# A change to a kernel

A Trainium2 kernel in raw Bass. Each change is traced through the code before it is run; then its result is given, and at the end why.

## The inputs

From the reference program:

~~~python
kernel_name = 'mk_xattn_ffn_d1_seqx_r4_4ab581'
~~~

The reference program's inputs, by name, type and shape:

~~~text
x: float32 [64, 128, 256]
ctx_1024: float32 [64, 128, 256]
L0_xattn_Wq: float32 [256, 256]
L0_xattn_bq: float32 [256]
L0_xattn_Wk: float32 [256, 256]
L0_xattn_bk: float32 [256]
L0_xattn_Wv: float32 [256, 256]
L0_xattn_bv: float32 [256]
L0_ffn_Wg: float32 [16, 256]
L0_ffn_W1: float32 [16, 256, 256]
L0_ffn_b1: float32 [16, 256]
L0_ffn_W2: float32 [16, 256, 256]
L0_ffn_b2: float32 [16, 256]
L0_ffn_W3: float32 [16, 256, 256]
L0_ffn_b3: float32 [16, 256]
~~~

## The kernel

This version passes the check below. Parts that the changes do not touch are left out, as marked.

~~~python
from contextlib import ExitStack
import concourse.bass as bass
from concourse import mybir
F32 = mybir.dt.float32
F16 = mybir.dt.float16
I32 = mybir.dt.int32
ALU = mybir.AluOpType
ACT = mybir.ActivationFunctionType
AX_X = mybir.AxisListType.X
P = 128
GB = 4
TB = 2
WS = 32.0
EPS = 1e-5
TOPK, NGRP, TOPG, ROUTE_SCALE = 4, 4, 2, 2.5
NOWHERE = 40000.0
SENTINEL = 9.0
STAGES = 4
def xattn_moe_kernel(nc, x, ctxT, wqkv, qk_bias, bv, wgT, wexpT, b13, b2, out):
    B, S, D = x.shape
    NE = b2.shape[0]
    DC = D // P
    T = B * S
    NB = T // P
    NG = NB // GB
    GT = GB * P
    EG = NE // NGRP
    W13 = 2 * D
    WE = DC * W13 + DC * D
    TR = TB * P
    NT = T * TOPK // TR + NE
    REG = T + TR
    ROW = 2 * D + 4 * NE
    W_AT, TO_AT = D, D + NE
    SCORE_SCALE = 1.0 / (float(D) ** 0.5)
    assert S == P and DC == 2 and NG % 2 == 0 and NG >= 2 * STAGES and NE == NG and NT % 2 == 0 and NE == 16
    x_rows = x.rearrange("(g b) s d -> g s b d", b=GB)
    rows_dram = nc.dram_tensor("expert_rows", [NE * REG + TR, ROW // 2], I32).ap()
    x2_dram = nc.dram_tensor("x2_rows", [T, D], F32).ap()
    y_dram = nc.dram_tensor("y_rows", [T * TOPK, D], F32).ap()
    x2_rows = x2_dram.rearrange("(g b s) d -> g s b d", b=GB, s=P)
    with ExitStack() as stack:
        def sb(name, shape, dt=F32):
            return stack.enter_context(nc.sbuf_tensor(name, shape, dt))
        def sem(name):
            return stack.enter_context(nc.semaphore(name))
        banks = [stack.enter_context(nc.psum_tensor(f"bank{i}", [P, 512], F32)) for i in range(8)]
# ... lines 48 to 52 left out
        ps_xt = banks[0:2]
# ... lines 54 to 57 left out
        before = sb("before", [P, P], F16)
        ones16 = sb("ones16", [P, P], F16)
        half = sb("half", [P, GB])
# ... lines 61 to 77 left out
        cin = sb("cin", [P, 2, DC, GT])
        xn = sb("xn", [P, GB, D])
        stat = sb("stat", [P, GB, 6])
        mv = sb("mv", [P, GB, 4])
        veps = sb("veps", [P, GB])
        rstd = sb("rstd", [P, GB])
        stat2 = sb("stat2", [P, GB, 6])
        mv2 = sb("mv2", [P, GB, 4])
        veps2 = sb("veps2", [P, GB])
        rstd2 = sb("rstd2", [P, GB])
        cT = sb("cT", [P, 2, DC, GT], F16)
        xT = sb("xT", [P, 2, DC, GT], F16)
        qT = sb("qT", [P, 2, DC, GT])
        kv = sb("kv", [P, 2, 2, DC * GT])
# ... lines 92 to 146 left out
        wt = sb("wt", [P, 2, TB, 2])
        y_to = sb("y_to", [P, 2, TB], I32)
        xt = cin[:, 1].rearrange("p c t -> p (c t)").bitcast(F16).rearrange("p (q h c t) -> p q h c t", q=2, h=2, c=DC)
# ... lines 150 to 154 left out
        CB = 2
        NC = NB // CB
# ... lines 157 to 161 left out
        small_in = sem("small_in")
        const_ok, setup_ok, w_ok = sem("const_ok"), sem("setup_ok"), sem("w_ok")
        b2_ok, b2_scaled = sem("b2_ok"), sem("b2_scaled")
        x_in, c_in, e_in = ([sem(f"{n}{k}") for k in range(2)] for n in ("x_in", "c_in", "e_in"))
        x2_out, rows_out = ([sem(f"{n}{k}") for k in range(2)] for n in ("x2_out", "rows_out"))
        stat_ok, mv_ok, veps_ok, rstd_ok = sem("stat_ok"), sem("mv_ok"), sem("veps_ok"), sem("rstd_ok")
        xn_ok = sem("xn_ok")
        c_hi, c_lo, x_turned, x_hi, x_lo = sem("c_hi"), sem("c_lo"), sem("x_turned"), sem("x_hi"), sem("x_lo")
        k_done, k_ok, v_done, v_ok, q_done, q_ok = sem("k_done"), sem("k_ok"), sem("v_done"), sem("v_ok"), sem("q_done"), sem("q_ok")
        e_hi, e_lo = sem("e_hi"), sem("e_lo")
        score_done, smax_ok, nmax_ok, prob_ok = sem("score_done"), sem("smax_ok"), sem("nmax_ok"), sem("prob_ok")
        rinv_ok, p_turned, p_ok, att_done, x2_ok = sem("rinv_ok"), sem("p_turned"), sem("p_ok"), sem("att_done"), sem("x2_ok")
        stat2_ok, mv2_ok, veps2_ok, rstd2_ok = sem("stat2_ok"), sem("mv2_ok"), sem("veps2_ok"), sem("rstd2_ok")
        x2n_ok, row_hi, row_lo = sem("x2n_ok"), sem("row_hi"), sem("row_lo")
# ... lines 176 to 179 left out
        wt_ok = sem("wt_ok")
        t_turned, xt_ok, h_done, silu_ok, hid_ok = sem("t_turned"), sem("xt_ok"), sem("h_done"), sem("silu_ok"), sem("hid_ok")
        h_hi, h_lo, y_done, ysum_ok, yw_ok, to_ok = sem("h_hi"), sem("h_lo"), sem("y_done"), sem("ysum_ok"), sem("yw_ok"), sem("to_ok")
# ... lines 183 to 187 left out
        SEL_AT, READ_AT, ROUTE_OPS = 18, 30, 33
        def wait(eng, s, value):
            if isinstance(value, int) and value <= 0:
                return
            eng.wait_ge(s, value)
        def arrived(eng, sems, g, par, per=16):
            eng.wait_ge(sems[par], per * (g // 2 + 1) if isinstance(g, int) else (per // 2) * (g - par) + per)
        def settled(eng, sems, g, par, per=16):
            if isinstance(g, int):
                wait(eng, sems[par], per * (g // 2))
            else:
                eng.wait_ge(sems[par], (per // 2) * (g - par))
        def pipeline(eng, step):
            def run(t, odd):
                def at(s, f):
                    if not isinstance(t, int) or 0 <= t - s < NG:
                        f(t - s, (odd + s) % 2)
                step(at)
            for t in range(STAGES):
                run(t, t % 2)
            with eng.Fori(STAGES // 2, NG // 2) as i:
                run(2 * i, 0)
                run(2 * i + 1, 1)
            for t in range(NG, NG + STAGES - 1):
                run(t, t % 2)
        def tiles(eng, first, body, last=None):
            for j in range(first):
                body(j, j % 2)
            with eng.Fori(first // 2, NT // 2) as i:
                body(2 * i, 0)
                body(2 * i + 1, 1)
        block = stack.enter_context(nc.Block())
        @block.sync
        def _(sp):
# ... lines 222 to 227 left out
            def load(g, par):
                wait(sp, c_lo, DC * (g - 1))
                sp.dma_start(cin[:, par], ctxT[g]).then_inc(c_in[par], 16)
                wait(sp, x2_ok, GB * (g - 1))
                sp.dma_start(xin[:, par], x_rows[g]).then_inc(x_in[par], 16)
                wait(sp, e_lo, g - 1)
                sp.dma_start(stage[:, par], wexpT[g]).then_inc(e_in[par], 16)
                if isinstance(g, int) and g == 1:
                    sp.wait_ge(setup_ok, 1)
                    for b in range(TB):
                        sp.dma_start(rows_dram[NE * REG + b * P:NE * REG + (b + 1) * P, :], pad_row[:, :].bitcast(I32)).then_inc(spare_in, 16)
            def store(g, par):
                sp.wait_ge(x2_ok, GB * (g + 1))
                sp.dma_start(x2_rows[g], x2[:, par]).then_inc(x2_out[par], 16)
            def step(at):
                at(0, load)
                at(1, store)
# ... lines 245 to 256 left out
            def load_tile(j, par):
                row = sp.value_load(tile_row[0:1, bass.ds(j, 1)], min_val=0, max_val=NE * REG)
                wait(sp, t_turned, j - 1)
                wait(sp, wt_ok, j - 1)
                sp.dma_start(rows_i[:, par, 0:TB], rows_dram[bass.ds(row, TR), :].rearrange("(b p) w -> p b w", p=P)).then_inc(t_in[par], 16)
            tiles(sp, 2, load_tile)
            def load_sum(n, par):
                if isinstance(n, int) and n == 0:
                    for k in range(2):
                        sp.wait_ge(y_out[k], 16 * TB * NT // 2)
                wait(sp, part_ok, n - 1)
                sp.dma_start(y4[par].rearrange("p b k d -> p b (k d)"), y_dram[bass.ds(n * (CB * P * TOPK), CB * P * TOPK), :]
                             .rearrange("(b p k) d -> p b (k d)", b=CB, k=TOPK)).then_inc(y_in[par], 16)
                wait(sp, res_ok, n - 1)
                sp.dma_start(x2r[:, par], x2_dram[bass.ds(n * (CB * P), CB * P), :].rearrange("(b p) d -> p b d", p=P)).then_inc(x2_in[par], 16)
# ... lines 272 to 277 left out
        def _(pool):
            n = [0]
            def const(ins):
                n[0] += 1
                ins.then_inc(const_ok, 1)
# ... lines 283 to 302 left out
            const(pool.tensor_scalar(first_row[:, :], first_row[:, :], float(REG), 1.0, ALU.mult, ALU.add))
            pool.wait_ge(const_ok, n[0])
            pool.tensor_copy(ident16[:, :], ident[:, :]).then_inc(setup_ok, 1)
            def carry(k):
                wait(pool, carried, k)
                pool.tensor_tensor(pool_carrier[:, :], half[:, 0:1], half[:, 1:2], ALU.add).then_inc(carried, 1)
            def power(g, par):
                pool.wait_ge(veps_ok, g + 1)
                pool.tensor_tensor(rstd[:, :], veps[:, :], half[:, :], ALU.pow).then_inc(rstd_ok, 1)
            def power2(g, par):
                pool.wait_ge(veps2_ok, g + 1)
                pool.tensor_tensor(rstd2[:, :], veps2[:, :], half[:, :], ALU.pow).then_inc(rstd2_ok, 1)
            def scatter(g, par):
                pool.wait_ge(route, ROUTE_OPS * (g + 1))
                pool.wait_ge(row_lo, g + 1)
                carry(g)
                for b in range(GB):
                    for k in range(TOPK):
                        pool.indirect_dma_start(rows_dram, bass.IndirectOffsetOnAxis(ap=row_at[:, par, b, k:k + 1], axis=0),
                                                rows_i[:, par, b], None).then_inc(rows_out[par], 16)
            def step(at):
                at(0, power)
                at(2, power2)
                at(3, scatter)
            pipeline(pool, step)
            pool.wait_ge(pad_ok, 1)
            for e in range(NE):
                for b in range(TB):
                    pool.indirect_dma_start(rows_dram, bass.IndirectOffsetOnAxis(ap=pad_idx[:, e, b:b + 1], axis=0),
                                            pad_row[:, :].bitcast(I32), None).then_inc(pad_in, 16)
            def send(j, par):
                pool.wait_ge(to_ok, j + 1)
                pool.wait_ge(yw_ok, TB * (j + 1))
                carry(j + NG)
                for b in range(TB):
                    pool.indirect_dma_start(y_dram, bass.IndirectOffsetOnAxis(ap=y_to[:, par, b:b + 1], axis=0),
                                            yw[:, par, b], None, bounds_check=T * TOPK - 1, oob_is_err=False).then_inc(y_out[par], 16)
            tiles(pool, 0, send)
            for par in range(2):
                pool.wait_ge(y_out[par], 16 * TB * NT // 2)
        @block.scalar
        def _(act):
            act.wait_ge(small_in, 16 * 5)
            act.mul(whi[:, :, :, :], wraw, WS).then_inc(w_ok, 1)
            act.mul(wg_hi[:, :, :], wg_raw[:, :, :], WS).then_inc(w_ok, 1)
            def split_c(g, par):
                arrived(act, c_in, g, par)
                for c in range(DC):
                    wait(act, v_done, 2 * g)
                    act.copy(cT[:, 0, c], cin[:, par, c]).then_inc(c_hi, 1)
            def split_e(g, par):
                arrived(act, e_in, g, par)
                act.mul(wexp[:, bass.ds(g, 1), 0, :].rearrange("p a w -> p (a w)"), stage[:, par], WS).then_inc(e_hi, 1)
            def split_x(g, par):
                for c in range(DC):
                    act.wait_ge(x_turned, DC * g + c + 1)
                    wait(act, q_done, DC * g)
                    act.copy(xT[:, 0, c], ps_turn[c][:, :]).then_inc(x_hi, 1)
            def projections(g, par):
                for c in range(DC):
                    act.wait_ge(k_done, DC * g + c + 1)
                    wait(act, score_done, g - 1)
                    act.activation(kT[:, par, c], ps_proj[c][:, :], ACT.Identity, bias=qkb[:, 1, c:c + 1], scale=1.0 / WS).then_inc(k_ok, 1)
                for c in range(DC):
                    act.wait_ge(q_done, DC * g + c + 1)
                    act.activation(qT[:, par, c], ps_proj[c][:, :], ACT.Identity, bias=qkb[:, 0, c:c + 1], scale=1.0 / WS).then_inc(q_ok, 1)
            def exponentials(g, par):
                act.wait_ge(nmax_ok, g + 1)
                wait(act, p_turned, g)
                wait(act, rinv_ok, g)
                for b in range(GB):
                    act.activation(prob[:, b], ps_score[:, b * P:(b + 1) * P], ACT.Exp, bias=nmax[:, b:b + 1],
                                   scale=SCORE_SCALE, accum_out=psums[:, b:b + 1]).then_inc(prob_ok, 1)
            def copy_p(g, par):
                act.wait_ge(p_turned, g + 1)
                wait(act, att_done, 2 * g)
                act.copy(pT[:, :, :], ps_prob[:, :].rearrange("p (b q) -> p b q", b=GB)).then_inc(p_ok, 1)
            def row_halves(g, par):
                act.wait_ge(x2n_ok, g + 1)
                settled(act, rows_out, g, par, 16 * GB * TOPK)
                act.copy(rows[:, par, :, 0:D], x2n[:, :, :]).then_inc(row_hi, 1)
            def copy_x2T(g, par):
                for h in range(2):
                    act.wait_ge(x2_turned, 2 * g + h + 1)
                    wait(act, gate_done, g)
                    act.copy(x2T[:, :, :, h * 2 * P:(h + 1) * 2 * P],
                             ps_turn[h][:, :].bitcast(F16).rearrange("p (h c t) -> p h c t", h=2, c=DC)).then_inc(x2T_ok, 1)
            def gate(g, par):
                act.wait_ge(gate_done, g + 1)
                wait(act, route, ROUTE_OPS * (g - 1) + SEL_AT)
                act.activation(gexp[:, :, :], ps_prob[:, 0:GB * NE].rearrange("p (b e) -> p b e", b=GB), ACT.Exp,
                               scale=-1.0 / WS).then_inc(gexp_ok, 1)
            def step(at):
                at(0, split_c)
                at(1, exponentials)
                at(2, row_halves)
                at(0, split_x)
                at(1, copy_p)
                at(2, copy_x2T)
                at(2, gate)
                at(0, split_e)
                at(0, projections)
# ... lines 405 to 407 left out
            act.wait_ge(table_ok, 1)
            def hidden(j, par):
                e = act.value_load(tile_exp[0:1, bass.ds(j, 1)], min_val=0, max_val=NE - 1)
                act.wait_ge(h_done, j + 1)
                wait(act, hid_ok, DC * (j - 1))
                for c in range(DC):
                    act.activation(silu[:, par, c], ps_h1[par][:, c * TR:(c + 1) * TR], ACT.Silu,
                                   bias=b13s[:, 0, c, bass.ds(e, 1)], scale=1.0 / WS).then_inc(silu_ok, 1)
                act.wait_ge(hid_ok, DC * (j + 1))
                wait(act, y_done, j - 1)
                act.copy(hT[:, par, 0], hid[:, par]).then_inc(h_hi, 1)
            def weigh(j, par):
                act.wait_ge(ysum_ok, j + 1)
                settled(act, y_out, j, par, 16 * TB)
                for b in range(TB):
                    act.mul(yw[:, par, b], ysum[:, par, b], wt[:, par, b, 0:1]).then_inc(yw_ok, 1)
# ... lines 424 to 432 left out
            def store(n, par):
                act.wait_ge(res_ok, n + 1)
                act.dma_start(out.rearrange("b s d -> (b s) d")[bass.ds(n * (CB * P), CB * P), :].rearrange("(b p) d -> p b d", p=P),
                              res[:, par]).then_inc(res_out[par], 16)
# ... lines 437 to 442 left out
        def _(dve):
# ... lines 444 to 449 left out
            dve.wait_ge(w_ok, 3)
            dve.tensor_scalar(b13s[:, 1], b13s[:, 1], WS, None, ALU.mult).then_inc(w_ok, 1)
            for lo_, raw_, hi_ in ((wlo, wraw, whi),):
                dve.scalar_tensor_tensor(out=lo_[:, :, :, :].rearrange("p n c f -> p (n c f)"),
                                         in0=raw_.rearrange("p n c f -> p (n c f)"), scalar=WS,
                                         in1=hi_[:, :, :, :].rearrange("p n c f -> p (n c f)"),
                                         op0=ALU.mult, op1=ALU.subtract).then_inc(w_ok, 1)
            dve.scalar_tensor_tensor(out=wg_lo[:, :, :].rearrange("p c e -> p (c e)"), in0=wg_raw[:, :, :].rearrange("p c e -> p (c e)"),
                                     scalar=WS, in1=wg_hi[:, :, :].rearrange("p c e -> p (c e)"),
                                     op0=ALU.mult, op1=ALU.subtract).then_inc(w_ok, 1)
            dve.wait_ge(setup_ok, 1)
            dve.tensor_copy(next_row[:, :], first_row[:, :]).then_inc(w_ok, 1)
            def moments(st, m, veps_, m_ok, v_ok, g):
                dve.tensor_tensor(m[:, :, 1], st[:, :, 1], st[:, :, 4], ALU.subtract).then_inc(m_ok, 1)
                dve.scalar_tensor_tensor(out=m[:, :, 2], in0=st[:, :, 2], scalar=EPS * D, in1=st[:, :, 5],
                                         op0=ALU.add, op1=ALU.add).then_inc(m_ok, 1)
                dve.wait_ge(m_ok, 4 * g + 2)
                dve.scalar_tensor_tensor(out=m[:, :, 0], in0=m[:, :, 1], scalar=0.5, in1=st[:, :, 4],
                                         op0=ALU.mult, op1=ALU.add).then_inc(m_ok, 1)
                dve.scalar_tensor_tensor(out=m[:, :, 3], in0=m[:, :, 1], scalar=0.25, in1=m[:, :, 1],
                                         op0=ALU.mult, op1=ALU.mult).then_inc(m_ok, 1)
                dve.wait_ge(m_ok, 4 * g + 4)
                dve.scalar_tensor_tensor(out=veps_[:, :], in0=m[:, :, 2], scalar=1.0 / D, in1=m[:, :, 3],
                                         op0=ALU.mult, op1=ALU.add).then_inc(v_ok, 1)
            def stats(g, par):
                arrived(dve, x_in, g, par)
                for b in range(GB):
                    dve.bn_stats(stat[:, b], xin[:, par, b]).then_inc(stat_ok, 1)
                dve.wait_ge(stat_ok, GB * (g + 1))
                moments(stat, mv, veps, mv_ok, veps_ok, g)
            def split_c(g, par):
                for c in range(DC):
                    dve.wait_ge(c_hi, DC * g + c + 1)
                    dve.tensor_tensor(cT[:, 1, c], cin[:, par, c], cT[:, 0, c], ALU.subtract).then_inc(c_lo, 1)
            def norm(g, par):
                dve.wait_ge(rstd_ok, g + 1)
                wait(dve, x_turned, DC * g)
                for b in range(GB):
                    last = dve.tensor_scalar(xn[:, b], xin[:, par, b], mv[:, b, 0:1], rstd[:, b:b + 1],
                                             ALU.subtract, ALU.mult)
                last.then_inc(xn_ok, 1)
            def split_x(g, par):
                for c in range(DC):
                    dve.wait_ge(x_hi, DC * g + c + 1)
                    dve.tensor_tensor(xT[:, 1, c], ps_turn[c][:, :], xT[:, 0, c], ALU.subtract).then_inc(x_lo, 1)
            def split_e(g, par):
                dve.wait_ge(e_hi, g + 1)
                dve.scalar_tensor_tensor(out=wexp[:, bass.ds(g, 1), 1, :].rearrange("p a w -> p (a w)"), in0=stage[:, par], scalar=WS,
                                         in1=wexp[:, bass.ds(g, 1), 0, :].rearrange("p a w -> p (a w)"),
                                         op0=ALU.mult, op1=ALU.subtract).then_inc(e_lo, 1)
            def values(g, par):
                for c in range(2):
                    dve.wait_ge(v_done, 2 * g + c + 1)
                    wait(dve, att_done, 2 * (g - 1))
                    dve.scalar_tensor_tensor(out=vv[:, par, 2 * c:2 * c + 2], in0=ps_proj[c][:, :].rearrange("p (b f) -> p b f", b=2),
                                             scalar=1.0 / WS, in1=bv_all[:, :].rearrange("p (a f) -> p a f", a=1).broadcast_to([P, 2, D]),
                                             op0=ALU.mult, op1=ALU.add).then_inc(v_ok, 1)
            def maxima(g, par):
                dve.wait_ge(score_done, g + 1)
                dve.tensor_reduce(smax[:, :], ps_score[:, :].rearrange("p (b k) -> p b k", b=GB), AX_X, ALU.max).then_inc(smax_ok, 1)
                dve.wait_ge(smax_ok, g + 1)
                wait(dve, prob_ok, GB * g)
                dve.tensor_scalar(nmax[:, :], smax[:, :], -SCORE_SCALE, None, ALU.mult).then_inc(nmax_ok, 1)
            def residual(g, par):
                dve.wait_ge(prob_ok, GB * (g + 1))
                dve.reciprocal(rinv[:, :], psums[:, :]).then_inc(rinv_ok, 1)
                dve.wait_ge(rinv_ok, g + 1)
                settled(dve, x2_out, g, par)
                for b in range(GB):
                    dve.wait_ge(att_done, 2 * g + b // 2 + 1)
                    dve.scalar_tensor_tensor(out=x2[:, par, b], in0=ps_att[b // 2][:, (b % 2) * D:(b % 2 + 1) * D],
                                             scalar=rinv[:, b:b + 1], in1=xin[:, par, b],
                                             op0=ALU.mult, op1=ALU.add).then_inc(x2_ok, 1)
            def stats2(g, par):
                dve.wait_ge(x2_ok, GB * (g + 1))
                for b in range(GB):
                    dve.bn_stats(stat2[:, b], x2[:, par, b]).then_inc(stat2_ok, 1)
                dve.wait_ge(stat2_ok, GB * (g + 1))
                moments(stat2, mv2, veps2, mv2_ok, veps2_ok, g)
            def norm2(g, par):
                dve.wait_ge(rstd2_ok, g + 1)
                wait(dve, row_hi, g)
                for b in range(GB):
                    last = dve.tensor_scalar(x2n[:, b], x2[:, par, b], mv2[:, b, 0:1], rstd2[:, b:b + 1],
                                             ALU.subtract, ALU.mult)
                last.then_inc(x2n_ok, 1)
            def row_halves(g, par):
                dve.wait_ge(row_hi, g + 1)
                dve.tensor_tensor(rows[:, par, :, D:2 * D], x2n[:, :, :], rows[:, par, :, 0:D], ALU.subtract).then_inc(row_lo, 1)
            n = [0]
            def seq(ins):
                n[0] += 1
                return ins.then_inc(route, 1)
            def settle(g):
                dve.wait_ge(route, ROUTE_OPS * g + n[0])
            def over(ap, k):
                return ap
# ... lines 547 to 570 left out
                def spread(t):
                    return t[:, :, :].rearrange("p b (g a) -> p b g a", a=1).broadcast_to([P, GB, NGRP, EG])
# ... lines 573 to 609 left out
            def place(g, par):
# ... lines 611 to 622 left out
                settle(g)
                settled(dve, rows_out, g, par, 16 * GB * TOPK)
                seq(dve.tensor_scalar(row_at[:, par], top_key[:, :, 0:TOPK], -1.0, None, ALU.add))
                assert n[0] == ROUTE_OPS, n[0]
            def step(at):
                at(0, stats)
                at(1, maxima)
                at(0, split_c)
                at(2, stats2)
                at(0, norm)
                at(2, norm2)
                at(2, row_halves)
                at(0, split_x)
                at(1, residual)
                at(3, choose)
                at(0, values)
                at(0, split_e)
                at(3, place)
            pipeline(dve, step)
            n[0] = 0
            def tab(ins):
                n[0] += 1
                ins.then_inc(table, 1)
                dve.wait_ge(table, n[0])
            dve.wait_ge(route, ROUTE_OPS * NG)
            dve.tensor_tensor(pad_idx[:, :, :], pad_at[:, :, :], next_row[:, :].rearrange("p (e a) -> p e a", a=1)
                              .broadcast_to([P, NE, TB]), ALU.add).then_inc(pad_ok, 1)
            tab(dve.tensor_tensor(cnt[:, :], next_row[0:1, :], first_row[0:1, :], ALU.subtract))
            tab(dve.tensor_scalar(cnt_i[:, :], cnt[:, :], float(TR - 1), None, ALU.add))
# ... lines 652 to 665 left out
            tab(dve.scalar_tensor_tensor(out=tile_b, in0=tile_r, scalar=float(TR), in1=tile_s, op0=ALU.mult, op1=ALU.add))
            tab(dve.tensor_scalar(tile_row, tile_b, float(NE * REG), None, ALU.min))
            dve.tensor_scalar(tile_exp, tile_e, float(NE - 1), None, ALU.min).then_inc(table_ok, 1)
            dve.wait_ge(table_ok, 1)
            dve.wait_ge(b2_scaled, 1)
            def copy_xt(j, par):
                e = dve.value_load(tile_exp[0:1, bass.ds(j, 1)], min_val=0, max_val=NE - 1)
                arrived(dve, t_in, j, par)
                wait(dve, yw_ok, TB * (j - 1))
                wait(dve, to_ok, j - 1)
                dve.tensor_copy(wt[:, par], tin_f[:, par, :, W_AT:W_AT + 2 * NE].rearrange("p b (s e) -> p b s e", e=NE)
                                [:, :, :, bass.ds(e, 1)].rearrange("p b s a -> p b (s a)")).then_inc(wt_ok, 1)
                dve.wait_ge(t_turned, j + 1)
                wait(dve, h_done, j - 1)
                dve.tensor_copy(xt[:, par], ps_xt[par][:, :].bitcast(F16).rearrange("p (h c t) -> p h c t", h=2, c=DC)).then_inc(xt_ok, 1)
            def hidden(j, par):
                e = dve.value_load(tile_exp[0:1, bass.ds(j, 1)], min_val=0, max_val=NE - 1)
                for c in range(DC):
                    dve.wait_ge(silu_ok, DC * j + c + 1)
                    if c == 0:
                        wait(dve, h_hi, j - 1)
                    dve.scalar_tensor_tensor(out=hid[:, par, c], in0=ps_h3[par][:, c * TR:(c + 1) * TR],
                                             scalar=b13s[:, 1, c, bass.ds(e, 1)], in1=silu[:, par, c],
                                             op0=ALU.add, op1=ALU.mult).then_inc(hid_ok, 1)
            def low(j, par):
                dve.wait_ge(h_hi, j + 1)
                dve.tensor_tensor(hT[:, par, 1], hid[:, par], hT[:, par, 0], ALU.subtract).then_inc(h_lo, 1)
            def results(j, par):
                e = dve.value_load(tile_exp[0:1, bass.ds(j, 1)], min_val=0, max_val=NE - 1)
                dve.wait_ge(y_done, j + 1)
                wait(dve, yw_ok, TB * (j - 1))
                dve.tensor_tensor(ysum[:, par], ps_y[par][:, :].rearrange("p (b d) -> p b d", b=TB),
                                  b2all[:, bass.ds(e, 1), :].broadcast_to([P, TB, D]), ALU.add).then_inc(ysum_ok, 1)
                settled(dve, y_out, j, par, 16 * TB)
                dve.tensor_copy(y_to[:, par], wt[:, par, :, 1]).then_inc(to_ok, 1)
            copy_xt(0, 0)
            copy_xt(1, 1)
            hidden(0, 0)
            low(0, 0)
            hidden(1, 1)
            low(1, 1)
            results(0, 0)
            with dve.Fori(1, NT // 2) as i:
                for k in range(2):
                    copy_xt(2 * i + k, k)
                    hidden(2 * i + k, k)
                    low(2 * i + k, k)
                    results(2 * i + k - 1, 1 - k)
            results(NT - 1, 1)
            def last_sum(n, par):
                arrived(dve, y_in, n, par)
                wait(dve, part1_ok, n)
                dve.tensor_tensor(part, y4[par][:, :, 0:2], y4[par][:, :, 2:4], ALU.add).then_inc(part_ok, 1)
                dve.wait_ge(part_ok, n + 1)
                wait(dve, res_ok, n)
                dve.tensor_tensor(part1, part[:, :, 0, :], part[:, :, 1, :], ALU.add).then_inc(part1_ok, 1)
                dve.wait_ge(part1_ok, n + 1)
                arrived(dve, x2_in, n, par)
                settled(dve, res_out, n, par)
                dve.tensor_tensor(res[:, par], part1, x2r[:, par], ALU.add).then_inc(res_ok, 1)
            for n_ in range(2):
                last_sum(n_, n_)
# ... lines 728 to 731 left out
        def _(pe):
            pe.wait_ge(setup_ok, 1)
            pe.wait_ge(w_ok, 7)
            PASSES = ((0, 0), (0, 1), (1, 0))
            W = (whi, wlo)
            G = (wg_hi, wg_lo)
            def product(out_ap, pairs):
                for k, (lhs, rhs) in enumerate(pairs):
                    last = pe.matmul(out_ap, lhs, rhs, start=(k == 0), stop=(k == len(pairs) - 1))
                return last
            def scores(g, par):
                pe.wait_ge(q_ok, DC * (g + 1))
                pe.wait_ge(k_ok, DC * (g + 1))
                wait(pe, prob_ok, GB * g)
                wait(pe, route, ROUTE_OPS * (g - 3) + READ_AT)
                for b in range(GB):
                    t = slice(b * P, (b + 1) * P)
                    last = product(ps_score[:, t], [(qT[:, par, c, t], kT[:, par, c, t]) for c in range(DC)])
                last.then_inc(score_done, 1)
            def turn_p(g, par):
                pe.wait_ge(prob_ok, GB * (g + 1))
                wait(pe, p_ok, g)
                wait(pe, gexp_ok, g - 1)
                for b in range(GB):
                    last = pe.transpose(ps_prob[:, b * P:(b + 1) * P], prob[:, b], ident[:, :])
                last.then_inc(p_turned, 1)
            def attend(g, par):
                pe.wait_ge(p_ok, g + 1)
                pe.wait_ge(v_ok, 2 * (g + 1))
                wait(pe, x2_ok, GB * g)
                for b in range(GB):
                    last = product(ps_att[b // 2][:, (b % 2) * D:(b % 2 + 1) * D], [(pT[:, b], vv[:, par, b])])
                    if b % 2:
                        last.then_inc(att_done, 1)
            def turn_x2(g, par):
                pe.wait_ge(row_hi, g + 1)
                pe.wait_ge(row_lo, g + 1)
                for h in range(2):
                    wait(pe, x_lo, DC * (g + 2) + h + 1 if not isinstance(g, int) else min(DC * (g + 2) + h + 1, DC * NG))
                    v = ps_turn[h][:, :].bitcast(F16).rearrange("p (h c t) -> p h c t", h=2, c=DC)
                    for b in range(2):
                        for a in range(2):
                            for c in range(DC):
                                last = pe.transpose(v[:, a, c, b * P:(b + 1) * P],
                                                    rows[:, par, 2 * h + b, a * D + c * P:a * D + (c + 1) * P], ident16[:, :])
                    last.then_inc(x2_turned, 1)
            def gate(g, par):
                pe.wait_ge(x2T_ok, 2 * (g + 1))
                wait(pe, p_ok, g + 2 if not isinstance(g, int) else min(g + 2, NG))
                for b in range(GB):
                    last = product(ps_prob[:, b * NE:(b + 1) * NE],
                                   [(x2T[:, a, c, b * P:(b + 1) * P], G[w][:, c]) for c in range(DC) for a, w in PASSES])
                last.then_inc(gate_done, 1)
            def turn_x(g, par):
                pe.wait_ge(xn_ok, g + 1)
                for c in range(DC):
                    wait(pe, x2T_ok, 2 * (g - 3) + c + 1)
                    wait(pe, x_lo, DC * (g - 1) + c + 1)
                    for b in range(GB):
                        last = pe.transpose(ps_turn[c][:, b * P:(b + 1) * P], xn[:, b, c * P:(c + 1) * P], ident[:, :])
                    last.then_inc(x_turned, 1)
            def project_kv(g, par):
                for f in range(DC):
                    pe.wait_ge(c_lo, DC * (g + 1))
                    wait(pe, q_ok, DC * (g - 1) + f + 1)
                    product(ps_proj[f][:, :], [(W[w][:, 1, c, f * P:(f + 1) * P], cT[:, a, c])
                                               for c in range(DC) for a, w in PASSES]).then_inc(k_done, 1)
                for h in range(2):
                    pe.wait_ge(k_ok, DC * g + h + 1)
                    for b in (2 * h, 2 * h + 1):
                        last = product(ps_proj[h][:, (b % 2) * D:(b % 2 + 1) * D],
                                       [(cT[:, a, c, b * P:(b + 1) * P], W[w][:, 2, c]) for c in range(DC) for a, w in PASSES])
                    last.then_inc(v_done, 1)
            def project_q(g, par):
                pe.wait_ge(x_lo, DC * (g + 1))
                for f in range(DC):
                    pe.wait_ge(v_ok, 2 * g + f + 1)
                    product(ps_proj[f][:, :], [(W[w][:, 0, c, f * P:(f + 1) * P], xT[:, a, c])
                                               for c in range(DC) for a, w in PASSES]).then_inc(q_done, 1)
            def ranks(g, par):
                pe.wait_ge(route, ROUTE_OPS * g + SEL_AT)
                wait(pe, prob_ok, GB * (g + 3) if not isinstance(g, int) else GB * min(g + 3, NG))
                pe.matmul(ps_rank, before[:, :], sel[:, :, 0:NE], start=True, stop=False, skip_group_check=True)
                for b in range(GB - 1):
                    pe.matmul(ps_rank[:, (b + 1) * NE:], ones16[:, :], sel[:, b:b + 1, 0:NE].broadcast_to([P, GB - 1 - b, NE]),
                              start=False, stop=(b == GB - 2), skip_group_check=True)
                for b in range(GB):
                    last = pe.matmul(ps_total, ones16[:, :], sel[:, b, 0:NE], start=(b == 0), stop=(b == GB - 1), skip_group_check=True)
                last.then_inc(rank_done, 1)
            def step(at):
                at(1, scores)
                at(0, turn_x)
                at(1, turn_p)
                at(2, turn_x2)
                at(1, attend)
                at(2, gate)
                at(0, project_kv)
                at(3, ranks)
                at(0, project_q)
            pipeline(pe, step)
            pe.wait_ge(table_ok, 1)
            def turn_tile(j, par):
                arrived(pe, t_in, j, par)
                wait(pe, xt_ok, j - 1)
                v = ps_xt[par][:, :].bitcast(F16).rearrange("p (h c t) -> p h c t", h=2, c=DC)
                for a in range(2):
                    for c in range(DC):
                        for b in range(TB):
                            last = pe.transpose(v[:, a, c, b * P:(b + 1) * P], tin[:, par, b, a * D + c * P:a * D + (c + 1) * P], ident16[:, :])
                last.then_inc(t_turned, 1)
            def up(j, par):
                e = pe.value_load(tile_exp[0:1, bass.ds(j, 1)], min_val=0, max_val=NE - 1)
                pe.wait_ge(xt_ok, j + 1)
                wait(pe, hid_ok, DC * (j - 1))
                for m, bank in enumerate((ps_h1[par], ps_h3[par])):
                    for i in range(DC):
                        at = m * D + i * P
                        last = product(bank[:, i * TR:(i + 1) * TR],
                                       [(wexp[:, bass.ds(e, 1), w, c * W13 + at:c * W13 + at + P].rearrange("p a f -> p (a f)"), xt[:, par, a, c])
                                        for c in range(DC) for a, w in PASSES])
                last.then_inc(h_done, 1)
            def down(j, par):
                e = pe.value_load(tile_exp[0:1, bass.ds(j, 1)], min_val=0, max_val=NE - 1)
                pe.wait_ge(h_hi, j + 1)
                pe.wait_ge(h_lo, j + 1)
                wait(pe, ysum_ok, j - 1)
                for b in range(TB):
                    last = product(ps_y[par][:, b * D:(b + 1) * D],
                                   [(hT[:, par, a, c, b * P:(b + 1) * P],
                                     wexp[:, bass.ds(e, 1), w, DC * W13 + c * D:DC * W13 + (c + 1) * D].rearrange("p a f -> p (a f)"))
                                    for c in range(DC) for a, w in PASSES])
                last.then_inc(y_done, 1)
            turn_tile(0, 0)
            turn_tile(1, 1)
            up(0, 0)
            up(1, 1)
            down(0, 0)
            turn_tile(2, 0)
            with pe.Fori(1, NT // 2 - 1) as i:
                for k in range(2):
                    turn_tile(2 * i + k + 1, 1 - k)
                    up(2 * i + k, k)
                    down(2 * i + k - 1, 1 - k)
            turn_tile(NT - 1, 1)
            up(NT - 2, 0)
            down(NT - 3, 1)
            up(NT - 1, 1)
            down(NT - 2, 0)
            down(NT - 1, 1)
_OUTS = [((64, 128, 256), 'float32')]
def kernel(**inputs):
    import numpy as _np
    import concourse.bacc as _bacc
    from concourse import mybir as _mybir
    from concourse.bass_utils import run_bass_kernel_spmd as _run
    a = {k: _np.asarray(v) for k, v in inputs.items()}
    E, D = a['L0_ffn_Wg'].shape
    C = D // P
    def chunks(w):
        w = w.reshape(*w.shape[:-2], C, P, w.shape[-1])
        return _np.swapaxes(w, -3, -2).reshape(*w.shape[:-3], P, C * w.shape[-1])
    flip = lambda w: _np.swapaxes(w, -1, -2)
    up = _np.concatenate([flip(a['L0_ffn_W1']), flip(a['L0_ffn_W3'])], axis=-1)
    laid = {
        'x': a['x'],
        'ctxT': a['ctx_1024'].reshape(-1, GB * P, C, P).transpose(0, 3, 2, 1),
        'wqkv': _np.stack([chunks(a[f'L0_xattn_W{n}']).reshape(P, C, D) for n in 'qkv'], axis=1),
        'qk_bias': _np.stack([a['L0_xattn_bq'].reshape(C, P).T, a['L0_xattn_bk'].reshape(C, P).T], axis=1),
        'bv': a['L0_xattn_bv'],
        'wgT': chunks(a['L0_ffn_Wg'].T).reshape(P, C, E),
        'wexpT': _np.concatenate([chunks(up), chunks(flip(a['L0_ffn_W2']))], axis=-1),
        'b13': _np.stack([a[f'L0_ffn_b{n}'].reshape(E, C, P).transpose(2, 1, 0) for n in '13'], axis=1),
        'b2': a['L0_ffn_b2'],
    }
    nc = _bacc.Bacc("TRN2", target_bir_lowering=False, num_devices=1)
    arrays, args = {}, []
    for name, v in laid.items():
        v = _np.ascontiguousarray(v)
        arrays[f"in_{name}_dram"] = v
        args.append(nc.dram_tensor(f"in_{name}_dram", v.shape, _mybir.dt.from_np(v.dtype), kind="ExternalInput").ap())
    for i, (shape, dtype) in enumerate(_OUTS):
        dt = _mybir.dt.from_np(_np.dtype(dtype))
        args.append(nc.dram_tensor(f"out_{i}_dram", shape, dt, kind="ExternalOutput").ap())
    xattn_moe_kernel(nc, *args)
    r = _run(nc, [arrays], core_ids=[0])
    got = tuple(r.results[0][f"out_{i}_dram"] for i in range(len(_OUTS)))
    return got[0]
~~~

## The check

Each version is built for the chip and then run in the instruction-level simulator with its race detector on. The run must end, and the outputs must be finite and agree with the reference within bounds. A version can fail by a data race, a semaphore race, a deadlock, NaN or inf, wrong values, a read of memory that it has not written, or a refusal by the build. The simulator fills memory that was never written with NaN and refuses most reads of bytes that still belong to an earlier tile. The race detector takes semaphore waits and drains, with what follows from them, as order. Queue order serves between TensorE's matmuls and transposes, except in the row-tile case below; on another engine it does not order a compute instruction's write after an earlier compute instruction's read, whatever the distance. It also counts as data races, when nothing orders them, two engines on one PSUM bank and 32-partition quadrant, reads included; two matmuls from different row tiles of one tiling mode into one bank and quadrant; and two Pool instructions in which different Q7 cores both read or both write the same 16 partitions, the cores being counted from each operand's start partition. A wait on an engine's compute instruction covers its earlier compute instructions. Most reads of SBUF or PSUM bytes last written under another tensor's name are refused, padding included.

## Change 1, to the kernel above

~~~diff
--- before.py
+++ after.py
@@ -81,6 +81,8 @@
         mv = sb("mv", [P, GB, 4])
         veps = sb("veps", [P, GB])
         rstd = sb("rstd", [P, GB])
+        lnv, rstd0, newton = sb("lnv", [P, GB]), sb("rstd0", [P, GB]), sb("newton", [P, 2, GB])
+        lnv2, rstd02, newton2 = sb("lnv2", [P, GB]), sb("rstd02", [P, GB]), sb("newton2", [P, 2, GB])
         stat2 = sb("stat2", [P, GB, 6])
         mv2 = sb("mv2", [P, GB, 4])
         veps2 = sb("veps2", [P, GB])
@@ -165,6 +167,8 @@
         x_in, c_in, e_in = ([sem(f"{n}{k}") for k in range(2)] for n in ("x_in", "c_in", "e_in"))
         x2_out, rows_out = ([sem(f"{n}{k}") for k in range(2)] for n in ("x2_out", "rows_out"))
         stat_ok, mv_ok, veps_ok, rstd_ok = sem("stat_ok"), sem("mv_ok"), sem("veps_ok"), sem("rstd_ok")
+        ln_ok, ln2_ok, rstd0_ok, rstd02_ok = sem("ln_ok"), sem("ln2_ok"), sem("rstd0_ok"), sem("rstd02_ok")
+        newton_ok, newton2_ok = sem("newton_ok"), sem("newton2_ok")
         xn_ok = sem("xn_ok")
         c_hi, c_lo, x_turned, x_hi, x_lo = sem("c_hi"), sem("c_lo"), sem("x_turned"), sem("x_hi"), sem("x_lo")
         k_done, k_ok, v_done, v_ok, q_done, q_ok = sem("k_done"), sem("k_ok"), sem("v_done"), sem("v_ok"), sem("q_done"), sem("q_ok")
@@ -306,12 +310,6 @@
             def carry(k):
                 wait(pool, carried, k)
                 pool.tensor_tensor(pool_carrier[:, :], half[:, 0:1], half[:, 1:2], ALU.add).then_inc(carried, 1)
-            def power(g, par):
-                pool.wait_ge(veps_ok, g + 1)
-                pool.tensor_tensor(rstd[:, :], veps[:, :], half[:, :], ALU.pow).then_inc(rstd_ok, 1)
-            def power2(g, par):
-                pool.wait_ge(veps2_ok, g + 1)
-                pool.tensor_tensor(rstd2[:, :], veps2[:, :], half[:, :], ALU.pow).then_inc(rstd2_ok, 1)
             def scatter(g, par):
                 pool.wait_ge(route, ROUTE_OPS * (g + 1))
                 pool.wait_ge(row_lo, g + 1)
@@ -321,8 +319,6 @@
                         pool.indirect_dma_start(rows_dram, bass.IndirectOffsetOnAxis(ap=row_at[:, par, b, k:k + 1], axis=0),
                                                 rows_i[:, par, b], None).then_inc(rows_out[par], 16)
             def step(at):
-                at(0, power)
-                at(2, power2)
                 at(3, scatter)
             pipeline(pool, step)
             pool.wait_ge(pad_ok, 1)
@@ -345,6 +341,16 @@
             act.wait_ge(small_in, 16 * 5)
             act.mul(whi[:, :, :, :], wraw, WS).then_inc(w_ok, 1)
             act.mul(wg_hi[:, :, :], wg_raw[:, :, :], WS).then_inc(w_ok, 1)
+            def power(g, par):
+                act.wait_ge(veps_ok, g + 1)
+                act.activation(lnv[:, :], veps[:, :], ACT.Ln).then_inc(ln_ok, 1)
+                act.wait_ge(ln_ok, g + 1)
+                act.activation(rstd0[:, :], lnv[:, :], ACT.Exp, scale=-0.5).then_inc(rstd0_ok, 1)
+            def power2(g, par):
+                act.wait_ge(veps2_ok, g + 1)
+                act.activation(lnv2[:, :], veps2[:, :], ACT.Ln).then_inc(ln2_ok, 1)
+                act.wait_ge(ln2_ok, g + 1)
+                act.activation(rstd02[:, :], lnv2[:, :], ACT.Exp, scale=-0.5).then_inc(rstd02_ok, 1)
             def split_c(g, par):
                 arrived(act, c_in, g, par)
                 for c in range(DC):
@@ -393,7 +399,9 @@
                 act.activation(gexp[:, :, :], ps_prob[:, 0:GB * NE].rearrange("p (b e) -> p b e", b=GB), ACT.Exp,
                                scale=-1.0 / WS).then_inc(gexp_ok, 1)
             def step(at):
+                at(0, power)
                 at(0, split_c)
+                at(2, power2)
                 at(1, exponentials)
                 at(2, row_halves)
                 at(0, split_x)
@@ -471,6 +479,13 @@
                 dve.wait_ge(m_ok, 4 * g + 4)
                 dve.scalar_tensor_tensor(out=veps_[:, :], in0=m[:, :, 2], scalar=1.0 / D, in1=m[:, :, 3],
                                          op0=ALU.mult, op1=ALU.add).then_inc(v_ok, 1)
+            def refine(y0, y0_ok, v, nw, nw_ok, y, y_ok, g):
+                dve.wait_ge(y0_ok, g + 1)
+                dve.scalar_tensor_tensor(out=nw[:, 0], in0=y0[:, :], scalar=-0.5, in1=y0[:, :], op0=ALU.mult, op1=ALU.mult).then_inc(nw_ok, 1)
+                dve.wait_ge(nw_ok, 2 * g + 1)
+                dve.tensor_tensor(nw[:, 1], nw[:, 0], v[:, :], ALU.mult).then_inc(nw_ok, 1)
+                dve.wait_ge(nw_ok, 2 * g + 2)
+                dve.scalar_tensor_tensor(out=y[:, :], in0=nw[:, 1], scalar=1.5, in1=y0[:, :], op0=ALU.add, op1=ALU.mult).then_inc(y_ok, 1)
             def stats(g, par):
                 arrived(dve, x_in, g, par)
                 for b in range(GB):
@@ -482,6 +497,7 @@
                     dve.wait_ge(c_hi, DC * g + c + 1)
                     dve.tensor_tensor(cT[:, 1, c], cin[:, par, c], cT[:, 0, c], ALU.subtract).then_inc(c_lo, 1)
             def norm(g, par):
+                refine(rstd0, rstd0_ok, veps, newton, newton_ok, rstd, rstd_ok, g)
                 dve.wait_ge(rstd_ok, g + 1)
                 wait(dve, x_turned, DC * g)
                 for b in range(GB):
@@ -527,6 +543,7 @@
                 dve.wait_ge(stat2_ok, GB * (g + 1))
                 moments(stat2, mv2, veps2, mv2_ok, veps2_ok, g)
             def norm2(g, par):
+                refine(rstd02, rstd02_ok, veps2, newton2, newton2_ok, rstd2, rstd2_ok, g)
                 dve.wait_ge(rstd2_ok, g + 1)
                 wait(dve, row_hi, g)
                 for b in range(GB):
@@ -626,10 +643,10 @@
                 assert n[0] == ROUTE_OPS, n[0]
             def step(at):
                 at(0, stats)
+                at(2, stats2)
                 at(1, maxima)
+                at(0, norm)
                 at(0, split_c)
-                at(2, stats2)
-                at(0, norm)
                 at(2, norm2)
                 at(2, row_halves)
                 at(0, split_x)
@@ -669,15 +686,16 @@
             dve.wait_ge(table_ok, 1)
             dve.wait_ge(b2_scaled, 1)
             def copy_xt(j, par):
+                dve.wait_ge(t_turned, j + 1)
+                wait(dve, h_done, j - 1)
+                dve.tensor_copy(xt[:, par], ps_xt[par][:, :].bitcast(F16).rearrange("p (h c t) -> p h c t", h=2, c=DC)).then_inc(xt_ok, 1)
+            def copy_wt(j, par):
                 e = dve.value_load(tile_exp[0:1, bass.ds(j, 1)], min_val=0, max_val=NE - 1)
                 arrived(dve, t_in, j, par)
                 wait(dve, yw_ok, TB * (j - 1))
                 wait(dve, to_ok, j - 1)
                 dve.tensor_copy(wt[:, par], tin_f[:, par, :, W_AT:W_AT + 2 * NE].rearrange("p b (s e) -> p b s e", e=NE)
                                 [:, :, :, bass.ds(e, 1)].rearrange("p b s a -> p b (s a)")).then_inc(wt_ok, 1)
-                dve.wait_ge(t_turned, j + 1)
-                wait(dve, h_done, j - 1)
-                dve.tensor_copy(xt[:, par], ps_xt[par][:, :].bitcast(F16).rearrange("p (h c t) -> p h c t", h=2, c=DC)).then_inc(xt_ok, 1)
             def hidden(j, par):
                 e = dve.value_load(tile_exp[0:1, bass.ds(j, 1)], min_val=0, max_val=NE - 1)
                 for c in range(DC):
@@ -692,25 +710,29 @@
                 dve.tensor_tensor(hT[:, par, 1], hid[:, par], hT[:, par, 0], ALU.subtract).then_inc(h_lo, 1)
             def results(j, par):
                 e = dve.value_load(tile_exp[0:1, bass.ds(j, 1)], min_val=0, max_val=NE - 1)
+                dve.wait_ge(wt_ok, j + 1)
                 dve.wait_ge(y_done, j + 1)
                 wait(dve, yw_ok, TB * (j - 1))
                 dve.tensor_tensor(ysum[:, par], ps_y[par][:, :].rearrange("p (b d) -> p b d", b=TB),
                                   b2all[:, bass.ds(e, 1), :].broadcast_to([P, TB, D]), ALU.add).then_inc(ysum_ok, 1)
                 settled(dve, y_out, j, par, 16 * TB)
                 dve.tensor_copy(y_to[:, par], wt[:, par, :, 1]).then_inc(to_ok, 1)
+            def tile_step(j, par, more):
+                if more:
+                    copy_xt(j + 1, 1 - par)
+                hidden(j, par)
+                low(j, par)
+                copy_wt(j, par)
+                if not isinstance(j, int) or j:
+                    results(j - 1, 1 - par)
             copy_xt(0, 0)
-            copy_xt(1, 1)
-            hidden(0, 0)
-            low(0, 0)
-            hidden(1, 1)
-            low(1, 1)
-            results(0, 0)
-            with dve.Fori(1, NT // 2) as i:
-                for k in range(2):
-                    copy_xt(2 * i + k, k)
-                    hidden(2 * i + k, k)
-                    low(2 * i + k, k)
-                    results(2 * i + k - 1, 1 - k)
+            tile_step(0, 0, True)
+            tile_step(1, 1, True)
+            with dve.Fori(1, NT // 2 - 1) as i:
+                tile_step(2 * i, 0, True)
+                tile_step(2 * i + 1, 1, True)
+            tile_step(NT - 2, 0, True)
+            tile_step(NT - 1, 1, False)
             results(NT - 1, 1)
             def last_sum(n, par):
                 arrived(dve, y_in, n, par)
@@ -861,22 +883,20 @@
                                      wexp[:, bass.ds(e, 1), w, DC * W13 + c * D:DC * W13 + (c + 1) * D].rearrange("p a f -> p (a f)"))
                                     for c in range(DC) for a, w in PASSES])
                 last.then_inc(y_done, 1)
+            def tile_step(j, par, more):
+                if more:
+                    turn_tile(j + 1, 1 - par)
+                up(j, par)
+                if not isinstance(j, int) or j:
+                    down(j - 1, 1 - par)
             turn_tile(0, 0)
-            turn_tile(1, 1)
-            up(0, 0)
-            up(1, 1)
-            down(0, 0)
-            turn_tile(2, 0)
+            tile_step(0, 0, True)
+            tile_step(1, 1, True)
             with pe.Fori(1, NT // 2 - 1) as i:
-                for k in range(2):
-                    turn_tile(2 * i + k + 1, 1 - k)
-                    up(2 * i + k, k)
-                    down(2 * i + k - 1, 1 - k)
-            turn_tile(NT - 1, 1)
-            up(NT - 2, 0)
-            down(NT - 3, 1)
-            up(NT - 1, 1)
-            down(NT - 2, 0)
+                tile_step(2 * i, 0, True)
+                tile_step(2 * i + 1, 1, True)
+            tile_step(NT - 2, 0, True)
+            tile_step(NT - 1, 1, False)
             down(NT - 1, 1)
 _OUTS = [((64, 128, 256), 'float32')]
 def kernel(**inputs):
~~~

### Trace

1. Hunks in diff order.
- Buffers: `lnv, rstd0, newton` and `lnv2, rstd02, newton2`, 128 bytes per partition altogether.
- Semaphores: six new ones.
- Pool: `power` and `power2` leave; `scatter` stays.
- ACT: `power` and `power2` become Ln then Exp with scale -0.5; in `step`, `power` goes first and `power2` after `split_c`.
- DVE: `refine`, three ops through `newton`, starts `norm` and `norm2`; `step` runs stats, stats2, maxima, norm, split_c.
- DVE tiles: `copy_xt` loses its `wt` part, now `copy_wt`; `results` waits on `wt_ok`; the order becomes `tile_step`.
- PE tiles: the same regrouping, so `turn_tile(2)` now precedes `up(1)`.

2. Are the new operands legal and written first? All are fp32 SBUF [P, 4]. `lnv` is written by Ln before Exp, which waits `ln_ok >= g + 1`. `rstd0` is read after `rstd0_ok >= g + 1`. `newton[:, 0]` and `[:, 1]` are each read after waits of 2g+1 and 2g+2, and `rstd` after `rstd_ok >= g + 1`. The Trainium skill's ScalarE page warns that an Rsqrt activation is inaccurate; this uses Ln and Exp instead. The `gate` Exp already has the no-bias form. Every read has its writer.

3. Does Ln(g+1) overwrite `lnv` under Exp(g)? ACT queue order is not enough. Ln(1) waits `veps_ok >= 2`. DVE issues that veps in stats(1), after norm(0), which waited `rstd0_ok >= 1`, the completion of Exp(0). The chain also covers refine(0)'s two reads of `rstd0`, as DVE waited `rstd_ok >= 1`. At a middle trip, g = 7, Ln waits 8 and DVE has waited `rstd0_ok >= 7`. The second norm has the same chain through stats2 and norm2. That closes both.

4. `rstd` and `newton` are now written by the engine that reads them. Can refine(g+1) write under norm(g)'s reads? stats(g+1) waits `stat_ok >= GB*(g+2)` on bn_stats that follow norm(g), and a wait on an engine's compute instruction covers its earlier compute instructions. `newton[:, 0]` is free after `nw_ok` 2g+2, `newton[:, 1]` after `rstd_ok` g+1. `veps` is read by Ln, covered by `rstd0_ok`, and by the second Newton op, covered by `nw_ok`. `mv` is rewritten only after that same `stat_ok` wait. Ordered by semaphores.

5. Removed Pool work: do its waits carry anything else? `scatter` waits `route` and `row_lo`; the latter follows DVE's wait on `row_hi`, so both row halves are covered. `half` is still read by `carry`, after Pool's `const_ok` wait. Nothing else printed rested on Pool's veps waits.

6. Does the new pipeline order lock up? Take tick t = 5. DVE stats(5) needs x_in, whose load waits x2_ok 16, given by residual(3) in tick 4. stats2(3) needs the same count 16. maxima(4) needs scores(4), which rests on tick-4 projections and exponentials. norm(5) needs ACT power(5), first in the ACT tick, fed by stats(5). ACT split_c needs v_done 10 from tick 4. power2(3) is fed by stats2(3), exponentials(4) by maxima(4). Then norm2 follows on DVE, and row halves and split_x on both engines.
PE runs scores(4) and turn_x(5), the latter after norm(5). turn_x2(3) needs x_lo 11 and 12 from split_x(5), which DVE does before residual(4). attend(4) needs copy_p(4), after ACT split_x. ACT gate(3) needs route from choose(2), ahead of values(5) on DVE. No cycle appears.
At the start t = 0 has only stage 0; at the drain stage 0 drops out and the `min(...)` waits cap the counts. The bodies of `choose` and `place` are partly left out, but their positions after residual and split_e are unchanged.

7. Does putting norm before split_c lose an order? norm still waits `x_turned` 2g before writing `xn`. split_c still waits `c_hi`, behind which ACT waited `v_done` 2g, so PE has finished the old `cT`. stats2 ahead of maxima writes only `stat2`, `mv2` and `veps2`; norm2's previous reads are covered by the `stat2_ok` wait. Closed.

8. Tile counts: T = 8192, NT = 32768/256 + 16 = 144. Static j = 0, 1, loop i = 1..70 gives j = 2..141, then 142, 143. DVE copies xt 0..143 once, wt 0..143 once, results 0..142 and then 143. PE turns 0..143, ups 0..143, downs 0..142 and then 143. Parities match: results(j-1, 1-par) at j = 2i uses j-1-par = 2i-2, an even offset as before.

9. Does the later `wt_ok` stall the loader against PE? turn_tile(2) needs load 2, which waits t_turned 1 and wt_ok 1. copy_wt(0) follows hidden(0) and low(0), which need only up(0), issued before turn_tile(2). In general turn_tile(j+1) needs copy_wt(j-1), which rests on up(j-1), one step earlier, plus weigh(j-3) through yw_ok 2(j-2). At j = 143 there is no further turn. ACT's tile order is left out. The earlier DVE order, which passes, had yw of j-2 awaited before hidden(j) and results(j-1) after it; so ACT had to offer weigh(j-2) before hidden(j) could be consumed, and weigh(j-1) only after it. The new DVE order asks no more: copy_wt(j) waits weigh(j-2) after hidden(j). No cycle.

10. Races on `wt` and the row tile. weigh(j) reads `wt` after `ysum_ok` j+1, and results(j) now waits `wt_ok` j+1 before ysum, so the write is visible. copy_wt(j) overwrites the slot of j-2 after yw_ok 2(j-1) and to_ok j-1, covering both readers. load_tile(j+2) waits t_turned j+1 and wt_ok j+1, so tile bytes survive until copied. The same waits keep a second load's increments off `t_in` until both waits on it have passed.

11. Races on `xt`, `hid`, `hT` and PSUM. copy_xt(j+1) waits t_turned j+2, PE having waited t_in, and h_done j, so up(j-1) has read the slot. turn_tile(j+2) waits xt_ok j+1 before reusing the `ps_xt` bank. hidden(j) overwrites `hid` after h_hi j-1 and after results(j-2) waited y_done j-1; down(j-2) waited h_lo, so low(j-2) has finished. That y_done also frees `hT`. up(j) waits hid_ok 2(j-1), down(j) waits ysum_ok j-1. Each bank handover keeps a semaphore.

12. Values: veps is a variance plus 1e-5, so Ln has a positive input. y(1.5 - 0.5 v y²) is one Newton step; a 1e-5 relative start error drops to fp32 rounding. Routing near ties could move only by rounding differences.

13. No fault stands. The riskiest new access is the Ln rewrite of `lnv`, closed by `act.wait_ge(veps_ok, g + 1)` behind DVE's `dve.wait_ge(y0_ok, g + 1)`; next is `wt`, closed by `dve.wait_ge(wt_ok, j + 1)`. What remains is unseen lines and rounding in the routing. The forecast is a pass.

Verdict before the run: it passes the check (chance of passing: 86 in 100).

### Result

The version passed the check.

## Why change 1 passed

A near version failed with a data race:

~~~text
RaceCondition: Single-core race (core 0)
READ(wt) without proper synchronization with prior op WRITE(wt) which is DVE instruction #2456, but this READ is only synchronized with DVE instructions through #2455.
Prior Instruction I-2913 : DVE TensorCopy out=[dt.float32@wt_set+4:[[8, 128], [1, 4]]] in=[dt.float32@rows_set:R[DVE_tmp_2918][[2304, 128], [288, 2], [16, 2]]]  update:S[wt_ok]++1
Current Instruction I-2959 : DVE TensorCopy wait:S[y_out1]>=2272 out=[dt.int32@y_to_set+2:[[4, 128], [1, 2]]] in=[dt.float32@wt_set+5:[[8, 128], [2, 2]]]  update:S[to_ok]++1
~~~

From that version to this one:

~~~diff
--- before.py
+++ after.py
@@ -711,4 +711,5 @@
             def results(j, par):
                 e = dve.value_load(tile_exp[0:1, bass.ds(j, 1)], min_val=0, max_val=NE - 1)
+                dve.wait_ge(wt_ok, j + 1)
                 dve.wait_ge(y_done, j + 1)
                 wait(dve, yw_ok, TB * (j - 1))
~~~

The weakest place is the end of the tile loop, where `results(143)` copies `wt` into `y_to`. DVE writes and reads `wt`, and the rule is that the read needs a wait or an explicit drain reaching the writing instruction.

In the near version most trips had that by another route. `low(j)` waits `h_hi`; ACT raised it after `hid_ok` of `hidden(j)`, and DVE issues `hidden(j)` after `copy_wt(j-1)`. So `results(j-1)` was covered through `results(142)`.

After `copy_wt(143)` no `hidden(144)` follows. The `y_done` wait reaches back through `down(143)` only to `low(143)`, which precedes `copy_wt(143)`. The message's `y_out1>=2272` is 32 × 71, the `settled` wait of tile 143; the read is one instruction short, #2455 against #2456.

`dve.wait_ge(wt_ok, j + 1)` supplies the missing order. The first kernel needed no such line: `copy_xt` wrote `wt` before `xt`, so `xt_ok`, then PE and `y_done`, covered it.

The Trainium skill's Vector engine page says a same-engine read-after-write is not safe by itself, but that one intervening DVE op removed the measured staleness. Other DVE ops lie between here, so harm on a chip is not shown.

The trace in hindsight. The forecast was right. Step 10 decided it by crediting the new `wt_ok` wait, which step 13 also names. It credits it for ACT's `weigh(j)`, which `ysum_ok` already covers; the reader that needs it is DVE's copy into `y_to` at tile 143, which the step counts only against a later overwrite, never as a read after `copy_wt(143)`. Step 9 rested on the left-out ACT tile order, argued from the earlier passing order. Step 6 leaned on partly omitted `choose` and `place`, and the 1e-5 start error in step 12 was assumed. The pass settles the lock-up and accuracy doubts for the simulator only.

To carry over. When a same-engine copy is moved later in a software pipeline, recheck which semaphore chain still reaches it before each read, especially on the last trip, where the next iteration's waits no longer stand in.
